# A change to a kernel

A Trainium2 kernel in Tile for eight cores. Each change is traced through the code before it is run; then its result is given, and at the end why.

## The inputs

From the reference program:

~~~python
kernel_name = 'mk_adj_ffn_d1_adj_r2_bdda69'
~~~

The reference program's inputs, by name, type and shape, before any split over the cores:

~~~text
x: bfloat16 [8192, 128]
adj: bfloat16 [8192, 8192]
L0_gnn_gcn_w: bfloat16 [128, 128]
L0_gnn_gcn_b: bfloat16 [128]
L0_gnn_ln_g: bfloat16 [128]
L0_gnn_ln_b: bfloat16 [128]
L0_gnn_w_in: bfloat16 [128, 512]
L0_gnn_conv_w: bfloat16 [256, 4]
L0_gnn_conv_b: bfloat16 [256]
L0_gnn_w_xp: bfloat16 [256, 40]
L0_gnn_w_dt: bfloat16 [8, 256]
L0_gnn_b_dt: bfloat16 [256]
L0_gnn_A_log: bfloat16 [256, 16]
L0_gnn_D_skip: bfloat16 [256]
L0_gnn_w_out: bfloat16 [256, 128]
L0_ffn_W_ih: bfloat16 [512, 128]
L0_ffn_W_hh: bfloat16 [512, 128]
L0_ffn_b_ih: bfloat16 [512]
L0_ffn_b_hh: bfloat16 [512]
L0_ffn_W_lin: bfloat16 [2, 128]
L0_ffn_b_lin: bfloat16 [2]
L0_ffn_fw_att: bfloat16 [1, 128]
L0_ffn_bw_att: bfloat16 [1, 128]
~~~

## The kernel

This version passes the check below. Parts that the changes do not touch are left out, as marked.

~~~python
import numpy as np
import concourse.bass as bass
from concourse import masks, mybir
A = mybir.ActivationFunctionType
O = mybir.AluOpType
BF = mybir.dt.bfloat16
F32 = mybir.dt.float32
G8 = [list(range(8))]
P = 128
NSEG = 4
NITER = 6
LAG = 4
RATE = 2.25
LOAD_HOPS = 5
ADJ_BUFS = 5
GATES = (0, 3, 1, 2)
EXP_LN = "natural_log_exp_and_others"
def input_shard_spec():
    return {}
class Kernel:
    def __init__(self, tc, ins, outs):
        self.tc, self.nc, self.ins, self.out = tc, tc.nc, ins, outs[0]
    def load_x(self, wp):
        nc = self.nc
        self.xo = wp.tile([P, NSEG, 2, P], BF, name="xo")
        xv = self.ins["x"].rearrange("(s r j p) d -> s p r j d", s=NSEG, r=8, j=2)
        for s in range(NSEG):
            (nc.sync, nc.scalar)[s % 2].dma_start(
                out=self.xo[:, s],
                in_=xv[s][:, bass.ds(self.pid, 1)].rearrange("p r j d -> p (r j) d"),
            )
        self.ident = wp.tile([P, P], BF, name="ident")
        masks.make_identity(nc, self.ident[:])
        self.eps = wp.tile([P, 1], F32, name="eps")
        nc.gpsimd.memset(self.eps[:], 1e-5)
        nc.scalar.preload_act_table_set(EXP_LN)
        self.rows_in = wp.tile([16, P], BF, name="rows_in")
        nc.gpsimd.memset(self.rows_in[:], 0.0)
        self.ones_row = wp.tile([1, 512], BF, name="ones_row")
    def load_consts(self, wp):
        nc, ins = self.nc, self.ins
        g = lambda k: ins["L0_gnn_" + k]
        f = lambda k: ins["L0_ffn_" + k]
        def get(q, name, shape, src, dtype=BF):
            t = wp.tile(shape, dtype, name=name)
            q.dma_start(out=t[:] if len(src.shape) == len(shape) else t[:].rearrange("p a b -> p (a b)"), in_=src)
            return t
        sy, po = nc.sync, nc.gpsimd
        row = lambda ap: ap.unsqueeze(0)
        self.gcn_w = get(sy, "gcn_w", [P, P], g("gcn_w")[:, :])
        self.gcn_b = get(sy, "gcn_b", [1, P], row(g("gcn_b")[:]))
        po.memset(self.ones_row[:], 1.0)
        R = self.rows_in
        sy.dma_start(out=R[0:1], in_=row(g("ln_g")[:]))
        sy.dma_start(out=R[1:2], in_=row(g("ln_b")[:]))
        sy.dma_start(out=R[2:4], in_=g("D_skip").rearrange("(m p) -> m p", p=P))
        sy.dma_start(out=R[4:5], in_=f("fw_att")[:, :])
        sy.dma_start(out=R[5:6], in_=f("bw_att")[:, :])
        sy.dma_start(out=R[6:8], in_=f("W_lin")[:, :])
        flat = g("A_log").rearrange("c n -> (c n)")
        for m in range(2):
            sy.dma_start(
                out=R[8 + 2 * m : 10 + 2 * m],
                in_=flat[bass.ds(self.pid * 256 + m * 2048, 256)].rearrange("(h l) -> h l", h=2),
            )
        self.w_in = get(sy, "w_in", [P, 512], g("w_in")[:, :])
        self.cw = get(
            sy, "cw", [P, 256, 4], g("conv_w")[:, :].rearrange("c k -> (c k)").unsqueeze(0).to_broadcast([P, 1024])
        )
        self.w_xp = get(po, "w_xp", [P, 2, 40], g("w_xp").rearrange("(m p) k -> p m k", p=P))
        self.w_dt = get(po, "w_dt", [8, 256], g("w_dt")[:, :])
        self.conv_row = get(po, "conv_row", [1, 256], row(g("conv_b")[:]))
        self.dt_row = get(po, "dt_row", [1, 256], row(g("b_dt")[:]))
        oh = np.zeros((32, 4, 8, 16), np.float32)
        for t in range(4):
            for c in range(8):
                oh[8 * t + c, t, c, :] = 1.0
        tab = nc.inline_tensor(oh.reshape(32, 512), name="oh_tab")
        self.oh = get(po, "oh", [32, 4, P], tab[:, :])
        tab = nc.inline_tensor(
            np.ascontiguousarray(oh.reshape(32, 4, 128).transpose(2, 1, 0)).reshape(128, 128), name="ohT_tab"
        )
        self.ohT = get(po, "ohT", [P, 4, 32], tab[:, :])
        self.w_out = get(po, "w_out", [P, 2, P], g("w_out").rearrange("(m p) d -> p m d", p=P))
        self.wih = get(po, "wih", [P, 4, P], f("W_ih").rearrange("(g p) d -> p g d", p=P))
        self.whh = get(po, "whh", [P, 4, P], f("W_hh").rearrange("(g p) d -> p g d", p=P))
        self.lb2 = wp.tile([2, 512], BF, name="lb2")
        po.dma_start(out=self.lb2[0:1], in_=row(f("b_ih")[:]))
        po.dma_start(out=self.lb2[1:2], in_=row(f("b_hh")[:]))
        self.blin = get(po, "blin", [P, 2], row(f("b_lin")[:]).to_broadcast([P, 2]))
        n = np.arange(32)
        before = (n[None, None, :] < (np.arange(4)[None, :] * 8 + np.arange(8)[:, None])[:, :, None]).astype(np.float32)
        tab = nc.inline_tensor(before.reshape(8, 128), name="before_tab")
        self.before = get(po, "before", [P, 4, 32], tab[bass.ds(self.pid, 1), :].to_broadcast([P, P]), F32)
    def prep_vectors(self, wp, pp):
        nc = self.nc
        ps = pp.tile([P, 8, P], BF, name="tp")
        nc.tensor.transpose(ps[:, 0, 0:16], self.rows_in[:], self.ident[0:16, 0:16])
        self.vec = wp.tile([P, 16], F32, name="vec")
        nc.scalar.activation(self.vec[:], ps[:, 0, 0:16], A.Copy)
        place = dict(ln_g=(0, 1), ln_b=(1, 1), D=(2, 2), fw=(4, 1), bw=(5, 1), W0=(6, 1), W1=(7, 1), alog=(8, 4))
        self.v = {k: self.vec[:, a : a + w] for k, (a, w) in place.items()}
    def prep_weights(self, wp, pp):
        nc = self.nc
        w_xp = self.w_xp
        self.wk = wp.tile([P, 4, 256], BF, name="wk")
        nc.vector.tensor_mul(
            self.wk[:],
            self.w_in[:, 0:256].unsqueeze(1).to_broadcast([P, 4, 256]),
            self.cw[:].rearrange("p c k -> p k c"),
        )
        ps = pp.tile([P, 8, P], BF, name="tp")
        for m in range(2):
            nc.tensor.transpose(ps[0:8, m], w_xp[:, m, 0:8], self.ident[:])
        xpT = wp.tile([8, 2, P], BF, name="xpT")
        nc.vector.tensor_copy(xpT[:], ps[0:8, 0:2])
        self.wc = wp.tile([P, 2, 256], BF, name="wc")
        pw = pp.tile([P, 512], F32, name="misc", bufs=1)
        for m in range(2):
            nc.tensor.matmul(pw[:, m * 256 : m * 256 + 256], xpT[:, m], self.w_dt[:], start=True, stop=True)
        nc.vector.tensor_copy(self.wc[:].rearrange("p m c -> p (m c)"), pw[:])
        self.Aneg = wp.tile([P, 4], F32, name="Aneg")
        nc.scalar.activation(self.Aneg[:], self.v["alog"], A.Exp)
        nc.vector.tensor_scalar(self.Aneg[:], self.Aneg[:], -1.0, None, O.mult)
    def prep_lstm(self, wp, pp):
        nc = self.nc
        self.wihT = wp.tile([P, 4, P], BF, name="wihT")
        self.whhT = wp.tile([P, 4, P], BF, name="whhT")
        for src, dst in ((self.wih, self.wihT), (self.whh, self.whhT)):
            ps = pp.tile([P, 8, P], BF, name="tp")
            for k in range(4):
                nc.tensor.transpose(ps[:, k], src[:, GATES[k]], self.ident[:])
            nc.scalar.activation(dst[:], ps[:, 0:4], A.Copy)
        e = nc.gpsimd
        self.ones2 = wp.tile([2, 512], BF, name="ones2")
        e.memset(self.ones2[:], 1.0)
        self.thr = wp.tile([P, 1], F32, name="thr")
        e.tensor_sub(self.thr[:], self.blin[:, 0:1], self.blin[:, 1:2])
        self.fmb = wp.tile([P, 1], F32, name="fmb")
        e.tensor_sub(self.fmb[:], self.v["fw"], self.v["bw"])
        nfw = wp.tile([P, 1], F32, name="nfw")
        e.tensor_scalar(nfw[:], self.v["fw"], -1.0, None, O.mult)
        self.diag = {}
        for key, sc in (("2", 2.0), ("nfw", nfw[:]), ("fmb", self.fmb[:])):
            t = wp.tile([P, P], BF, name="diag" + key)
            e.tensor_scalar(t[:], self.ident[:], sc, None, O.mult)
            self.diag[key] = t
        self.W1c = wp.tile([P, P], BF, name="W1c")
        e.tensor_copy(self.W1c[:], self.v["W1"].to_broadcast([P, P]))
        self.W0c = wp.tile([P, P], BF, name="W0c")
        e.tensor_scalar(self.W0c[:], self.v["W0"].to_broadcast([P, P]), -1.0, None, O.mult)
    def rstd(self, out, var):
        nc = self.nc
        nc.scalar.activation(out, var, A.Ln, bias=self.eps[:])
        nc.scalar.activation(out, out, A.Exp, scale=-0.5)
    def norm_x(self, sp, dst):
        nc, tc = self.nc, self.tc
        mine = sp.tile([P, 8, P], BF, name="xn_mine", bufs=1)
        mv = sp.tile([P, 8, 2], F32, name="mv", bufs=1)
        rs = sp.tile([P, 8], F32, name="rs8", bufs=1)
        with tc.collective(replica_groups=G8, shared_outs=[dst[:]], sems=1) as cc:
            (r,) = cc.sems
            n = 0
            for h in range(2):
                sl = slice(4 * h, 4 * h + 4)
                for i in range(4 * h, 4 * h + 4):
                    st = sp.tile([P, 6], F32, name="st", bufs=4)
                    nc.vector.bn_stats(st[:], self.xo[:, i // 2, i % 2])
                    nc.vector.bn_aggr(mv[:, i], st[:])
                self.rstd(rs[:, sl], mv[:, sl, 1])
            for h in range(2):
                sl = slice(4 * h, 4 * h + 4)
                for i in range(4 * h, 4 * h + 4):
                    (nc.gpsimd if i % 4 == 3 else nc.vector).tensor_scalar(
                        mine[:, i], self.xo[:, i // 2, i % 2], mv[:, i, 0:1], rs[:, i : i + 1], O.subtract, O.mult
                    )
                n += cc.remote_dma_broadcast_einops(
                    dst[:, :, sl], mine[:, sl], remote_sem=r, repeat="R p i d -> S p R i d"
                )
            cc.wait_inc(r, n, acquire=[dst[:]])
    def load_adj(self, n):
        if n >= 32:
            return
        s, j, hf = n // 8, n // 4 % 2, n % 4
        av = self.ins["adj"].rearrange("(s r j p) k -> s j r p k", s=NSEG, r=8, j=2)
        raw = self.pools["adj"].tile([P, 16, P], BF, name="raw")
        self.nc.sync.dma_start(
            out=raw[:].rearrange("p t k -> p (t k)"),
            in_=av[s][j][bass.ds(self.pid, 1), :, hf * 2048 : hf * 2048 + 2048].rearrange("r p k -> (r p) k"),
        )
        self.raws[n] = raw
    def adj_stream(self):
        nc = self.nc
        pp = self.pools["psum"]
        aT = {}
        todo = []
        def mm(q):
            b, hf = q // 4, q % 4
            if hf == 0:
                self.agg[b] = pp.tile([P, P], F32, name="agg", bufs=1)
            for k in range(16):
                nc.tensor.matmul(
                    self.agg[b][:], self.xn[:, k // 2, hf * 2 + k % 2], aT[q][:, k],
                    start=hf + k == 0, stop=hf == 3 and k == 15,
                )
            del aT[q]
            if hf == 3:
                aggT = self.pools["work"].tile([P, P], BF, name="aggT")
                nc.scalar.activation(aggT[:], self.agg.pop(b)[:], A.Copy)
                self.chains.append(self.rows(b, aggT))
        for q in range(32):
            raw = self.raws.pop(q)
            aT[q] = self.pools["adjT"].tile([P, 16, P], BF, name="aT")
            for i in range(2):
                ps = pp.tile([P, 8, P], BF, name="tp")
                for k in range(8):
                    nc.tensor.transpose(ps[:, k], raw[:, i * 8 + k], self.ident[:])
                if (q * 2 + i) % self.split == self.split - 1:
                    nc.vector.tensor_copy(aT[q][:, i * 8 : i * 8 + 8], ps[:])
                else:
                    nc.scalar.activation(aT[q][:, i * 8 : i * 8 + 8], ps[:], A.Copy)
                if i == 1:
                    self.load_adj(q + ADJ_BUFS)
                    todo.append(q)
                if len(todo) > LAG:
                    mm(todo.pop(0))
                if todo and q >= 2 * LAG and len(todo) > 1:
                    mm(todo.pop(0))
                yield
        while todo:
            mm(todo.pop(0))
            yield
    def rows(self, b, aggT):
        nc = self.nc
        sp, pp = self.pools["work"], self.pools["psum"]
        s, j = b // 2, b % 2
        if j == 0:
            self.hT[s] = self.pools["seg"].tile([P, 4 + 256], BF, name="hT")
        hT = self.hT[s]
        yield
        yield from self.take("misc")
        hp = pp.tile([P, 512], F32, name="misc", bufs=1)
        nc.tensor.matmul(hp[:, 0:P], aggT[:], self.gcn_w[:], start=True, stop=False)
        nc.tensor.matmul(hp[:, 0:P], self.ones_row[:, 0:P], self.gcn_b[:], start=False, stop=True)
        hr = sp.tile([P, P], F32, name="hr")
        nc.scalar.activation(hr[:], hp[:, 0:P], A.Relu)
        self.locks.discard("misc")
        yield
        st = sp.tile([P, 6], F32, name="st", bufs=4)
        mv = sp.tile([P, 2], F32, name="mv1")
        nc.vector.bn_stats(st[:], hr[:])
        nc.vector.bn_aggr(mv[:], st[:])
        rs = sp.tile([P, 1], F32, name="rs1")
        self.rstd(rs[:], mv[:, 1:2])
        yield
        hn = sp.tile([P, P], BF, name="hn")
        nc.vector.tensor_scalar(hn[:], hr[:], mv[:, 0:1], rs[:], O.subtract, O.mult)
        yield
        ps = pp.tile([P, 8, P], BF, name="tp")
        nc.tensor.transpose(ps[:, 0], hn[:], self.ident[:])
        nc.vector.tensor_scalar(
            hT[:, 4 + j * P : 4 + j * P + P], ps[:, 0], self.v["ln_g"], self.v["ln_b"], O.mult, O.add
        )
        if j == 1:
            self.chains.append(self.front(s))
        yield
    def take(self, key):
        while key in self.locks:
            yield
        self.locks.add(key)
    def front(self, s):
        nc, tc = self.nc, self.tc
        sp, pp, seg = self.pools["work"], self.pools["psum"], self.pools["seg"]
        yield from self.take("front")
        hT = self.hT.pop(s)
        edge = seg.tile([P, 9, 4], BF, name="edge")
# ... lines 277 to 286 left out
        sz = seg.tile([P, 2, 256], BF, name="sz")
        u = sp.tile([P, 2, 256], BF, name="u")
        flat = lambda t: t[:].rearrange("p m t -> p (m t)")
        zp = pp.tile([P, 512], F32, name="fr")
# ... lines 291 to 301 left out
        xc = pp.tile([P, 512], F32, name="fr")
# ... lines 303 to 312 left out
        dp = pp.tile([P, 512], F32, name="fr")
# ... lines 314 to 318 left out
        bc = pp.tile([P, 512], F32, name="fr")
        for k in range(2):
            nc.tensor.matmul(bc[0:32, 0:256], self.w_xp[:, k, 8:40], u[:, k], start=k == 0, stop=k == 1)
        sf = sp.tile([P, 512], F32, name="sf", bufs=1)
        nc.vector.tensor_scalar(sf[:], dp[:], 30.0, None, O.min)
        bcs = sp.tile([32, 256], BF, name="bcs")
        nc.vector.tensor_copy(bcs[:], bc[0:32, 0:256])
        yield
        nc.scalar.activation(sf[:], sf[:], A.Exp)
        nc.scalar.activation(sf[:], sf[:], A.Ln, bias=1.0)
        yield
        dd = sp.tile([P, 2, 2, 256], BF, name="dd")
        half = lambda t: t[:].rearrange("p (m t) -> p m t", m=2)
        nc.vector.tensor_tensor(dd[:, :, 0], half(sf), half(dp), O.max)
        nc.vector.tensor_mul(dd[:, :, 1], dd[:, :, 0], u[:])
        uds = seg.tile([P, 2, 256], BF, name="uds")
        rx = self.pools["dram"].tile([32, 2, 8, 256], BF, name="rx")
        bca = self.pools["dram"].tile([32, 8, 256], BF, name="bca")
        with tc.collective(replica_groups=G8, shared_outs=[rx[:], bca[:]], sems=1) as cc:
            (sem,) = cc.sems
            n = 0
# ... lines 340 to 353 left out
        for _ in range(LOAD_HOPS):
            yield
        self.loaded.add(s)
    def load_scan(self, s):
        nc = self.nc
        rx, bca, _, _ = self.ready[s]
        sp = self.pools["scan"]
        T = 2048
        dt = sp.tile([32, T], BF, name="dt")
        nc.sync.dma_start(out=dt[:], in_=rx[:, 0].rearrange("c r t -> c (r t)"))
        rep = {}
        for key, lo in (("B", 0), ("C", 16)):
            rep[key] = sp.tile([P, T], BF, name=key + "rep")
            nc.sync.dma_start(
                out=rep[key][:],
                in_=bca[lo : lo + 16].rearrange("n r t -> n (r t)").unsqueeze(0).to_broadcast([8, 16, T]),
            )
            if key == "B":
                self.load_dtu(s, 0)
        self.reps[s] = (dt, rep)
    def load_dtu(self, s, t):
        rx = self.ready[s][0]
        dtu = self.pools["scan"].tile([P, 2048], BF, name="dtu")
        self.nc.sync.dma_start(
            out=dtu[:],
            in_=rx[8 * t : 8 * t + 8, 1].rearrange("c r t -> c (r t)").unsqueeze(1).to_broadcast([8, 16, 2048]),
        )
        self.dtus[s, t] = dtu
    def decays(self, s, t, half):
        nc = self.nc
        dt = self.reps[s][0]
        if half == 0:
            self.dAs[s, t] = self.pools["scan"].tile([P, 2048], F32, name="dA")
        dA = self.dAs[s, t]
        for c in range(2 * half, 2 * half + 2):
            ps = self.pools["psum"].tile([P, 512], F32, name="rep")
            nc.tensor.matmul(ps[:], self.oh[:, t], dt[:, c * 512 : c * 512 + 512], start=True, stop=True)
            nc.scalar.activation(dA[:, c * 512 : c * 512 + 512], ps[:], A.Exp, scale=self.Aneg[:, t : t + 1])
    def scan_step(self, s, t, c):
        nc = self.nc
        sp = self.pools["scan"]
        dA, dtu, rep = self.dAs[s, t], self.dtus[s, t], self.reps[s][1]
        if c == 0:
            self.h = sp.tile([P, 2048], BF, name="h")
            self.chs.setdefault(s, []).append(sp.tile([P, 2048], BF, name="hc", bufs=6))
        h, hc = self.h, self.chs[s][t]
        sl = slice(c * 1024, c * 1024 + 1024)
        nc.vector.tensor_mul(dtu[:, sl], dtu[:, sl], rep["B"][:, sl])
        init = h[:, 1023:1024] if c else (0.0 if s == 0 else self.state[:, t : t + 1])
        nc.vector.tensor_tensor_scan(h[:, sl], dA[:, sl], dtu[:, sl], init, O.mult, O.add)
        if c == 1 and s < NSEG - 1:
            nc.gpsimd.tensor_copy(self.state[:, t : t + 1], h[:, 2047:2048])
        nc.gpsimd.tensor_mul(hc[:, sl], h[:, sl], rep["C"][:, sl])
        ns, nt = (s, t + 1) if t < 3 else (s + 1, 0)
        if c == 0 and t < 3:
            self.load_dtu(s, t + 1)
        if ns in self.loaded and ((ns, nt) not in self.dAs or c == 1):
            for half in (range(2) if c == 1 and (ns, nt) not in self.dAs else (c,)):
                self.decays(ns, nt, half)
    def back(self, s):
        nc, tc = self.nc, self.tc
        sp, pp, seg = self.pools["work"], self.pools["psum"], self.pools["seg"]
        _, _, sz, uds = self.ready.pop(s)
# ... lines 417 to 419 left out
        yp = pp.tile([P, 512], F32, name="misc", bufs=1)
# ... lines 421 to 427 left out
        ys = sp.tile([P, 8, 2, 32], BF, name="ys")
        nc.scalar.activation(ys[:].rearrange("p r j c -> p (r j c)"), yp[:], A.Copy)
        self.locks.discard("misc")
        yT = sp.tile([P, 8, 2, 32], BF, name="yT")
# ... lines 432 to 441 left out
        tmp = sp.tile([P, 2, 2, P], BF, name="tmp", bufs=1)
# ... lines 443 to 449 left out
        ps = pp.tile([P, 8, P], BF, name="tp")
# ... lines 451 to 453 left out
        y2 = sp.tile([P, 2, 256], BF, name="y2")
        yv = ps[:, 0:4].rearrange("p (m j) t -> p m (j t)", m=2)
        nc.vector.tensor_mul(y2[:], yv, sz[:])
        nc.vector.tensor_add(y2[:], y2[:], uds[:])
        yield
        both = sp.tile([P, 2, 2, P], BF, name="both")
        yield from self.take("misc")
        x2 = pp.tile([P, 512], F32, name="misc", bufs=1)
        mv = sp.tile([P, 2, 2], F32, name="mv2")
        rs = sp.tile([P, 2], F32, name="rs2")
        for j in range(2):
# ... lines 465 to 468 left out
            st = sp.tile([P, 6], F32, name="st", bufs=4)
            nc.vector.bn_stats(st[:], xj)
            nc.vector.bn_aggr(mv[:, j], st[:])
        self.rstd(rs[:], mv[:, :, 1])
        yield
        nc.scalar.activation(both[:, 0], x2[:, 0:256].rearrange("p (j d) -> p j d", j=2), A.Copy)
        for j in range(2):
            nc.vector.tensor_scalar(
                both[:, 1, j], x2[:, j * P : j * P + P], mv[:, j, 0:1], rs[:, j : j + 1], O.subtract, O.mult
            )
        self.locks.discard("misc")
        yield
        ps = pp.tile([P, 8, P], BF, name="tp")
# ... lines 482 to 486 left out
        dst = self.x2all[:, :, s * 2048 : s * 2048 + 2048].rearrange("p v (r t) -> p v r t", r=8)
        with tc.collective(replica_groups=G8, shared_outs=[dst], sems=1) as cc:
            (sem,) = cc.sems
            n = cc.remote_dma_broadcast_einops(dst, snd, remote_sem=sem, repeat="R p v t -> S p v R t")
            cc.wait_inc(sem, n, acquire=[dst])
        yield
    def lstm(self, lp, pp):
        nc, tc = self.nc, self.tc
        G = pp.tile([P, 2, 4, 512], F32, name="G", bufs=1)
# ... lines 496 to 499 left out
        for it in range(NITER):
            E = lp.tile([P, 40, 2], F32, name="E", bufs=2)
            nc.gpsimd.memset(E[:, 0:1], 0.0)
            for hf in range(2):
# ... lines 504 to 515 left out
                io = lp.tile([P, 2, 512], BF, name="io")
                sf = lp.tile([P, 512], F32, name="sf")
                tg = lp.tile([P, 512], BF, name="tg")
# ... lines 519 to 522 left out
                c = lp.tile([P, 2, 256], F32, name="c")
# ... lines 524 to 527 left out
                th = lp.tile([P, 2, 256], BF, name="th")
                nc.scalar.activation(th[:], c[:], A.Tanh)
                H = lp.tile([P, 2, 256], BF, name="H%d" % hf)
                nc.vector.tensor_mul(H[:], th[:], two(io[:, 1]))
                D = lp.tile([P, 2, 257], BF, name="D%d" % hf)
# ... lines 533 to 538 left out
                snd = lp.tile([P, 2, 2], F32, name="snd%d" % hf)
# ... lines 540 to 542 left out
                with tc.collective(replica_groups=G8, shared_outs=[dst], sems=1) as cc:
                    (sem,) = cc.sems
                    n = cc.remote_dma_broadcast_einops(dst, snd[:], remote_sem=sem, repeat="R p s v -> S p s R v")
                    cc.wait_inc(sem, n, acquire=[dst])
                old = bnd[hf]
                bnd[hf] = lp.tile([P, 2, 2], F32, name="bnd%d" % hf)
# ... lines 549 to 558 left out
    def attention(self, lp, pp):
        nc, tc = self.nc, self.tc
        w = lp.tile([P, 4, 256], BF, name="w", bufs=1)
        inc = lp.tile([P, 4, 256], BF, name="inc", bufs=1)
        tot = lp.tile([P, 4], F32, name="tot", bufs=1)
        one = lp.tile([P, 256], BF, name="one", bufs=1)
        nc.gpsimd.memset(one[:], 1.0)
        for hf in range(2):
            H = self.H[hf]
            ps = pp.tile([P, 2, 256], F32, name="lg", bufs=2)
# ... lines 569 to 575 left out
        tots = lp.tile([P, 4, 8], F32, name="tots", bufs=1)
# ... lines 577 to 581 left out
        m8 = lp.tile([P, 4, 32], F32, name="m8", bufs=1)
        nc.vector.tensor_mul(m8[:], tv.unsqueeze(1).to_broadcast([P, 4, 32]), self.before[:])
        off = lp.tile([P, 4], F32, name="off", bufs=1)
        al = lp.tile([P, 1], F32, name="al", bufs=1)
# ... lines 586 to 589 left out
        cb = lp.tile([P, 4, P], BF, name="cb", bufs=1)
        nc.vector.tensor_copy(cb[:], off[:].unsqueeze(2).to_broadcast([P, 4, P]))
        po = pp.tile([P, 4, 2, P], F32, name="po", bufs=1)
        res = lp.tile([P, 4, 2, P], BF, name="res", bufs=1)
        for s in range(4):
            H = self.H[s // 2][:, s % 2]
# ... lines 596 to 608 left out
        fin = lp.tile([P, 4, 8, 2 * P], BF, name="fin", bufs=1)
# ... lines 610 to 619 left out
    def hop(self):
        for g in list(self.chains):
            if next(g, "end") == "end":
                self.chains.remove(g)
    def pipeline(self, wp, pp):
        adj = self.adj_stream()
        self.split = 2
        n = 0
        while 0 not in self.loaded:
            next(adj, None)
            if n == 5:
                self.prep_vectors(wp, pp)
            if n == 8:
                self.prep_weights(wp, pp)
            self.hop()
            n += 1
        self.split = 4
        self.decays(0, 0, 0)
        self.decays(0, 0, 1)
        credit = 0.0
        for s in range(NSEG):
            while s not in self.loaded:
                next(adj, None)
                self.hop()
            if (s, 0) not in self.dAs:
                self.decays(s, 0, 0)
                self.decays(s, 0, 1)
            for t in range(4):
                for c in range(2):
                    self.scan_step(s, t, c)
                    for _ in range(3):
                        self.hop()
                        credit += RATE / 3
                        if credit >= 1.0:
                            credit -= 1.0
                            next(adj, None)
            if s == 0:
                self.prep_lstm(wp, pp)
            self.chains.append(self.back(s))
        while self.chains:
            self.hop()
    def run(self):
        nc, tc = self.nc, self.tc
        self.pid = nc.partition_id()
        self.vpid = self.gpid = self.pid
        self.chains, self.locks, self.loaded, self.agg = [], set(), set(), {}
        self.raws, self.hT, self.ready, self.reps, self.dtus, self.dAs, self.chs = {}, {}, {}, {}, {}, {}, {}
        with tc.sbuf_pool(name="w", bufs=1) as wp, tc.tile_pool(name="keep", bufs=1, space=bass.MemoryType.DRAM) as kp:
            self.x2all = kp.tile([P, 2, 8192], BF, name="x2all")
            self.xT = wp.tile([P, NSEG, 2, 256], BF, name="xT")
            self.state = wp.tile([P, 4], F32, name="state")
            with (
                tc.sbuf_pool(name="xn", bufs=1) as xp,
                tc.sbuf_pool(name="adj", bufs=ADJ_BUFS) as ap,
                tc.sbuf_pool(name="adjT", bufs=6) as atp,
                tc.sbuf_pool(name="work", bufs=2) as sp,
                tc.sbuf_pool(name="seg", bufs=3) as seg,
                tc.sbuf_pool(name="scan", bufs=2) as scp,
                tc.tile_pool(name="dram", bufs=2, space=bass.MemoryType.DRAM) as dp,
                tc.psum_pool(name="ps", bufs=2) as pp,
                tc.manual_schedule(),
            ):
                self.pools = dict(adj=ap, adjT=atp, work=sp, seg=seg, scan=scp, dram=dp, psum=pp)
                self.xn = xp.tile([P, 8, 8, P], BF, name="xn")
                self.load_x(wp)
                for n in range(ADJ_BUFS):
                    self.load_adj(n)
                self.norm_x(sp, self.xn)
                self.load_consts(wp)
                self.pipeline(wp, pp)
            with tc.sbuf_pool(name="lstm", bufs=2) as lp:
                with tc.psum_pool(name="ps2", bufs=1) as pp, tc.manual_schedule():
                    self.lstm(lp, pp)
                with tc.psum_pool(name="ps3", bufs=1) as pp:
                    self.attention(lp, pp)
def kernel(tc, ins, outs):
    Kernel(tc, ins, outs).run()
~~~

## The check

Each version is built for the chip and then run in the instruction-level simulator with its race detector on. The run must end, and the outputs must be finite and agree with the reference within bounds. A version can fail by a data race, a semaphore race, a deadlock, NaN or inf, wrong values, a read of memory that it has not written, or a refusal by the build. The simulator fills memory that was never written with NaN and refuses most reads of bytes that still belong to an earlier tile. Tile gives a tile its slot at its first write; tiles of one tag take their slots in the order in which the code first writes them, while other ready work may be reordered; a deadlock over slots is found when the kernel is built.

## Change 1, to the kernel above

~~~diff
--- before.py
+++ after.py
@@ -5,14 +5,16 @@
 O = mybir.AluOpType
 BF = mybir.dt.bfloat16
 F32 = mybir.dt.float32
+U32 = mybir.dt.uint32
 G8 = [list(range(8))]
 P = 128
 NSEG = 4
 NITER = 6
-LAG = 4
 RATE = 2.25
-LOAD_HOPS = 5
-ADJ_BUFS = 5
+LOAD_HOPS = 6
+DVE_HOP = 3
+ADJ_BUFS = 3
+ON_PE = [False] * 8 + [True] * 8
 GATES = (0, 3, 1, 2)
 EXP_LN = "natural_log_exp_and_others"
 def input_shard_spec():
@@ -22,13 +24,14 @@
         self.tc, self.nc, self.ins, self.out = tc, tc.nc, ins, outs[0]
     def load_x(self, wp):
         nc = self.nc
+        self.xl = wp.tile([P, 2, 2, 2, P], BF, name="xl")
+        xv = self.ins["x"].rearrange("(h p r f) d -> p r h (f d)", h=2, p=P, r=8)
+        for h in range(2):
+            (nc.sync, nc.scalar)[h].dma_start(
+                out=self.xl[:, h].rearrange("p b e d -> p (b e d)"),
+                in_=xv[:, bass.ds(self.pid, 1), h].rearrange("p o f -> p (o f)"),
+            )
         self.xo = wp.tile([P, NSEG, 2, P], BF, name="xo")
-        xv = self.ins["x"].rearrange("(s r j p) d -> s p r j d", s=NSEG, r=8, j=2)
-        for s in range(NSEG):
-            (nc.sync, nc.scalar)[s % 2].dma_start(
-                out=self.xo[:, s],
-                in_=xv[s][:, bass.ds(self.pid, 1)].rearrange("p r j d -> p (r j) d"),
-            )
         self.ident = wp.tile([P, P], BF, name="ident")
         masks.make_identity(nc, self.ident[:])
         self.eps = wp.tile([P, 1], F32, name="eps")
@@ -37,40 +40,44 @@
         self.rows_in = wp.tile([16, P], BF, name="rows_in")
         nc.gpsimd.memset(self.rows_in[:], 0.0)
         self.ones_row = wp.tile([1, 512], BF, name="ones_row")
-    def load_consts(self, wp):
-        nc, ins = self.nc, self.ins
+    def fetch(self, q, name, shape, src, dtype=BF):
+        t = self.wp.tile(shape, dtype, name=name)
+        q.dma_start(out=t[:] if len(src.shape) == len(shape) else t[:].rearrange("p a b -> p (a b)"), in_=src)
+        return t
+    def load_consts_early(self):
+        nc, ins, get = self.nc, self.ins, self.fetch
         g = lambda k: ins["L0_gnn_" + k]
         f = lambda k: ins["L0_ffn_" + k]
-        def get(q, name, shape, src, dtype=BF):
-            t = wp.tile(shape, dtype, name=name)
-            q.dma_start(out=t[:] if len(src.shape) == len(shape) else t[:].rearrange("p a b -> p (a b)"), in_=src)
-            return t
-        sy, po = nc.sync, nc.gpsimd
         row = lambda ap: ap.unsqueeze(0)
-        self.gcn_w = get(sy, "gcn_w", [P, P], g("gcn_w")[:, :])
-        self.gcn_b = get(sy, "gcn_b", [1, P], row(g("gcn_b")[:]))
-        po.memset(self.ones_row[:], 1.0)
+        ac, po = nc.scalar, nc.gpsimd
         R = self.rows_in
-        sy.dma_start(out=R[0:1], in_=row(g("ln_g")[:]))
-        sy.dma_start(out=R[1:2], in_=row(g("ln_b")[:]))
-        sy.dma_start(out=R[2:4], in_=g("D_skip").rearrange("(m p) -> m p", p=P))
-        sy.dma_start(out=R[4:5], in_=f("fw_att")[:, :])
-        sy.dma_start(out=R[5:6], in_=f("bw_att")[:, :])
-        sy.dma_start(out=R[6:8], in_=f("W_lin")[:, :])
+        self.gcn_w = get(ac, "gcn_w", [P, P], g("gcn_w")[:, :])
+        self.gcn_b = get(ac, "gcn_b", [1, P], row(g("gcn_b")[:]))
+        ac.dma_start(out=R[0:1], in_=row(g("ln_g")[:]))
+        ac.dma_start(out=R[1:2], in_=row(g("ln_b")[:]))
+        ac.dma_start(out=R[2:4], in_=g("D_skip").rearrange("(m p) -> m p", p=P))
+        ac.dma_start(out=R[4:5], in_=f("fw_att")[:, :])
+        ac.dma_start(out=R[5:6], in_=f("bw_att")[:, :])
+        ac.dma_start(out=R[6:8], in_=f("W_lin")[:, :])
         flat = g("A_log").rearrange("c n -> (c n)")
         for m in range(2):
-            sy.dma_start(
+            ac.dma_start(
                 out=R[8 + 2 * m : 10 + 2 * m],
                 in_=flat[bass.ds(self.pid * 256 + m * 2048, 256)].rearrange("(h l) -> h l", h=2),
             )
-        self.w_in = get(sy, "w_in", [P, 512], g("w_in")[:, :])
-        self.cw = get(
-            sy, "cw", [P, 256, 4], g("conv_w")[:, :].rearrange("c k -> (c k)").unsqueeze(0).to_broadcast([P, 1024])
-        )
+        self.w_in = get(po, "w_in", [P, 512], g("w_in")[:, :])
+        self.cw = get(po, "cw", [1, 1024], row(g("conv_w")[:, :].rearrange("c k -> (c k)")))
         self.w_xp = get(po, "w_xp", [P, 2, 40], g("w_xp").rearrange("(m p) k -> p m k", p=P))
         self.w_dt = get(po, "w_dt", [8, 256], g("w_dt")[:, :])
         self.conv_row = get(po, "conv_row", [1, 256], row(g("conv_b")[:]))
         self.dt_row = get(po, "dt_row", [1, 256], row(g("b_dt")[:]))
+    def load_consts_late(self):
+        nc, ins, get = self.nc, self.ins, self.fetch
+        g = lambda k: ins["L0_gnn_" + k]
+        f = lambda k: ins["L0_ffn_" + k]
+        row = lambda ap: ap.unsqueeze(0)
+        po = nc.gpsimd
+        po.memset(self.ones_row[:], 1.0)
         oh = np.zeros((32, 4, 8, 16), np.float32)
         for t in range(4):
             for c in range(8):
@@ -82,16 +89,22 @@
         )
         self.ohT = get(po, "ohT", [P, 4, 32], tab[:, :])
         self.w_out = get(po, "w_out", [P, 2, P], g("w_out").rearrange("(m p) d -> p m d", p=P))
+        xv = ins["x"].rearrange("(s r j p) d -> s p r j d", s=NSEG, r=8, j=2)
+        for s in range(NSEG):
+            po.dma_start(
+                out=self.xo[:, s],
+                in_=xv[s][:, bass.ds(self.gpid, 1)].rearrange("p r j d -> p (r j) d"),
+            )
         self.wih = get(po, "wih", [P, 4, P], f("W_ih").rearrange("(g p) d -> p g d", p=P))
         self.whh = get(po, "whh", [P, 4, P], f("W_hh").rearrange("(g p) d -> p g d", p=P))
-        self.lb2 = wp.tile([2, 512], BF, name="lb2")
+        self.lb2 = self.wp.tile([2, 512], BF, name="lb2")
         po.dma_start(out=self.lb2[0:1], in_=row(f("b_ih")[:]))
         po.dma_start(out=self.lb2[1:2], in_=row(f("b_hh")[:]))
         self.blin = get(po, "blin", [P, 2], row(f("b_lin")[:]).to_broadcast([P, 2]))
         n = np.arange(32)
         before = (n[None, None, :] < (np.arange(4)[None, :] * 8 + np.arange(8)[:, None])[:, :, None]).astype(np.float32)
         tab = nc.inline_tensor(before.reshape(8, 128), name="before_tab")
-        self.before = get(po, "before", [P, 4, 32], tab[bass.ds(self.pid, 1), :].to_broadcast([P, P]), F32)
+        self.before = get(po, "before", [P, 4, 32], tab[bass.ds(self.gpid, 1), :].to_broadcast([P, P]), F32)
     def prep_vectors(self, wp, pp):
         nc = self.nc
         ps = pp.tile([P, 8, P], BF, name="tp")
@@ -104,11 +117,16 @@
         nc = self.nc
         w_xp = self.w_xp
         self.wk = wp.tile([P, 4, 256], BF, name="wk")
-        nc.vector.tensor_mul(
-            self.wk[:],
-            self.w_in[:, 0:256].unsqueeze(1).to_broadcast([P, 4, 256]),
-            self.cw[:].rearrange("p c k -> p k c"),
-        )
+        for h in range(2):
+            cs = pp.tile([P, 512], F32, name="rep")
+            nc.tensor.matmul(
+                cs[:], self.ones_row[:, 0:P], self.cw[:, h * 512 : h * 512 + 512], start=True, stop=True
+            )
+            nc.vector.tensor_mul(
+                self.wk[:, :, h * P : h * P + P],
+                self.w_in[:, h * P : h * P + P].unsqueeze(1).to_broadcast([P, 4, P]),
+                cs[:].rearrange("p (c k) -> p k c", k=4),
+            )
         ps = pp.tile([P, 8, P], BF, name="tp")
         for m in range(2):
             nc.tensor.transpose(ps[0:8, m], w_xp[:, m, 0:8], self.ident[:])
@@ -155,6 +173,8 @@
         nc.scalar.activation(out, out, A.Exp, scale=-0.5)
     def norm_x(self, sp, dst):
         nc, tc = self.nc, self.tc
+        xl = self.xl[:].rearrange("p h b e d -> p (h b e) d")
+        dv = dst[:].rearrange("p h (r b) e d -> p h r (b e d)", r=8)
         mine = sp.tile([P, 8, P], BF, name="xn_mine", bufs=1)
         mv = sp.tile([P, 8, 2], F32, name="mv", bufs=1)
         rs = sp.tile([P, 8], F32, name="rs8", bufs=1)
@@ -165,70 +185,98 @@
                 sl = slice(4 * h, 4 * h + 4)
                 for i in range(4 * h, 4 * h + 4):
                     st = sp.tile([P, 6], F32, name="st", bufs=4)
-                    nc.vector.bn_stats(st[:], self.xo[:, i // 2, i % 2])
+                    nc.vector.bn_stats(st[:], xl[:, i])
                     nc.vector.bn_aggr(mv[:, i], st[:])
                 self.rstd(rs[:, sl], mv[:, sl, 1])
             for h in range(2):
                 sl = slice(4 * h, 4 * h + 4)
                 for i in range(4 * h, 4 * h + 4):
                     (nc.gpsimd if i % 4 == 3 else nc.vector).tensor_scalar(
-                        mine[:, i], self.xo[:, i // 2, i % 2], mv[:, i, 0:1], rs[:, i : i + 1], O.subtract, O.mult
+                        mine[:, i], xl[:, i], mv[:, i, 0:1], rs[:, i : i + 1], O.subtract, O.mult
                     )
                 n += cc.remote_dma_broadcast_einops(
-                    dst[:, :, sl], mine[:, sl], remote_sem=r, repeat="R p i d -> S p R i d"
+                    dv[:, h], mine[:, sl].rearrange("p i d -> p (i d)"), remote_sem=r, repeat="R p f -> S p R f"
                 )
             cc.wait_inc(r, n, acquire=[dst[:]])
     def load_adj(self, n):
-        if n >= 32:
+        if n >= 16:
             return
-        s, j, hf = n // 8, n // 4 % 2, n % 4
-        av = self.ins["adj"].rearrange("(s r j p) k -> s j r p k", s=NSEG, r=8, j=2)
-        raw = self.pools["adj"].tile([P, 16, P], BF, name="raw")
-        self.nc.sync.dma_start(
-            out=raw[:].rearrange("p t k -> p (t k)"),
-            in_=av[s][j][bass.ds(self.pid, 1), :, hf * 2048 : hf * 2048 + 2048].rearrange("r p k -> (r p) k"),
-        )
+        nc = self.nc
+        s, j, h = n // 4, n // 2 % 2, n % 2
+        cols = slice(h * 4096, h * 4096 + 4096)
+        raw = self.pools["adj"].tile([P, 4096], BF, name="raw")
+        if ON_PE[n]:
+            av = self.ins["adj"].rearrange("(s r j p) k -> s j r p k", s=NSEG, r=8, j=2)
+            nc.sync.dma_start(
+                out=raw[:], in_=av[s][j][bass.ds(self.pid, 1), :, cols].rearrange("r p k -> (r p) k")
+            )
+        else:
+            av = self.ins["adj"].rearrange("(s r j g p) k -> s j r p g k", s=NSEG, r=8, j=2, g=4)
+            for a in range(4):
+                lo = h * 4096 + a * 1024
+                nc.sync.dma_start(
+                    out=raw[32 * a : 32 * a + 32].rearrange("p (g k) -> p g k", g=4),
+                    in_=av[s][j][bass.ds(self.pid, 1), :, :, lo : lo + 1024].rearrange("r p g k -> (r p) g k"),
+                )
         self.raws[n] = raw
     def adj_stream(self):
         nc = self.nc
         pp = self.pools["psum"]
-        aT = {}
         todo = []
-        def mm(q):
-            b, hf = q // 4, q % 4
-            if hf == 0:
-                self.agg[b] = pp.tile([P, P], F32, name="agg", bufs=1)
-            for k in range(16):
-                nc.tensor.matmul(
-                    self.agg[b][:], self.xn[:, k // 2, hf * 2 + k % 2], aT[q][:, k],
-                    start=hf + k == 0, stop=hf == 3 and k == 15,
-                )
-            del aT[q]
-            if hf == 3:
-                aggT = self.pools["work"].tile([P, P], BF, name="aggT")
-                nc.scalar.activation(aggT[:], self.agg.pop(b)[:], A.Copy)
-                self.chains.append(self.rows(b, aggT))
-        for q in range(32):
-            raw = self.raws.pop(q)
-            aT[q] = self.pools["adjT"].tile([P, 16, P], BF, name="aT")
-            for i in range(2):
-                ps = pp.tile([P, 8, P], BF, name="tp")
+        def products(count):
+            for _ in range(count):
+                if not todo:
+                    return
+                n, aT, i = todo.pop(0)
+                blk, h = n // 2, n % 2
+                if h + i == 0:
+                    self.agg[blk] = pp.tile([P, P], F32, name="agg", bufs=1)
                 for k in range(8):
-                    nc.tensor.transpose(ps[:, k], raw[:, i * 8 + k], self.ident[:])
-                if (q * 2 + i) % self.split == self.split - 1:
-                    nc.vector.tensor_copy(aT[q][:, i * 8 : i * 8 + 8], ps[:])
-                else:
-                    nc.scalar.activation(aT[q][:, i * 8 : i * 8 + 8], ps[:], A.Copy)
-                if i == 1:
-                    self.load_adj(q + ADJ_BUFS)
-                    todo.append(q)
-                if len(todo) > LAG:
-                    mm(todo.pop(0))
-                if todo and q >= 2 * LAG and len(todo) > 1:
-                    mm(todo.pop(0))
-                yield
+                    b, e = i * 4 + k // 2, k % 2
+                    if ON_PE[n]:
+                        moving = aT[:, (2 * b + e) * P : (2 * b + e) * P + P]
+                    else:
+                        moving = aT[:].rearrange("p (g b r e) -> p b e g r", g=4, b=16, r=32)[:, b, e]
+                    nc.tensor.matmul(
+                        self.agg[blk][:], self.xn[:, h, b, e], moving,
+                        start=h + i + k == 0, stop=h == 1 and i == 3 and k == 7,
+                    )
+                if h == 1 and i == 3:
+                    aggT = self.pools["work"].tile([P, P], BF, name="aggT")
+                    nc.scalar.activation(aggT[:], self.agg.pop(blk)[:], A.Copy)
+                    self.chains.append([0, self.rows(blk, aggT)])
+        for n in range(16):
+            raw = self.raws.pop(n)
+            aT = self.pools["adjT"].tile([P, 4096], BF, name="aT")
+            if ON_PE[n]:
+                rv = raw[:].rearrange("p (k b e) -> p b e k", b=16, e=2)
+                for i in range(4):
+                    ps = pp.tile([P, 8, P], BF, name="tp")
+                    for k in range(8):
+                        nc.tensor.transpose(ps[:, k], rv[:, i * 4 + k // 2, k % 2], self.ident[:])
+                    nc.scalar.activation(
+                        aT[:, i * 1024 : i * 1024 + 1024], ps[:].rearrange("p k r -> p (k r)"), A.Copy
+                    )
+                    if i == 3:
+                        self.load_adj(n + ADJ_BUFS)
+                    todo.append((n, aT, i))
+                    if len(todo) > 4:
+                        products(len(todo) - 4)
+                    yield
+            else:
+                for i in range(2):
+                    sl = slice(i * 2048, i * 2048 + 2048)
+                    nc.vector.transpose(
+                        out=aT[:, sl].bitcast(U32).rearrange("p (q r) -> p q r", r=32),
+                        in_=raw[:, sl].bitcast(U32).rearrange("p (g c b) -> p g b c", g=2, c=32),
+                    )
+                    if i == 1:
+                        self.load_adj(n + ADJ_BUFS)
+                    products(2)
+                    yield
+                todo += [(n, aT, i) for i in range(4)]
         while todo:
-            mm(todo.pop(0))
+            products(2)
             yield
     def rows(self, b, aggT):
         nc = self.nc
@@ -250,19 +298,20 @@
         mv = sp.tile([P, 2], F32, name="mv1")
         nc.vector.bn_stats(st[:], hr[:])
         nc.vector.bn_aggr(mv[:], st[:])
+        yield DVE_HOP
         rs = sp.tile([P, 1], F32, name="rs1")
         self.rstd(rs[:], mv[:, 1:2])
         yield
         hn = sp.tile([P, P], BF, name="hn")
         nc.vector.tensor_scalar(hn[:], hr[:], mv[:, 0:1], rs[:], O.subtract, O.mult)
-        yield
+        yield DVE_HOP
         ps = pp.tile([P, 8, P], BF, name="tp")
         nc.tensor.transpose(ps[:, 0], hn[:], self.ident[:])
-        nc.vector.tensor_scalar(
-            hT[:, 4 + j * P : 4 + j * P + P], ps[:, 0], self.v["ln_g"], self.v["ln_b"], O.mult, O.add
+        nc.scalar.activation(
+            hT[:, 4 + j * P : 4 + j * P + P], ps[:, 0], A.Identity, bias=self.v["ln_b"], scale=self.v["ln_g"]
         )
         if j == 1:
-            self.chains.append(self.front(s))
+            self.chains.append([0, self.front(s)])
         yield
     def take(self, key):
         while key in self.locks:
@@ -322,8 +371,8 @@
         sf = sp.tile([P, 512], F32, name="sf", bufs=1)
         nc.vector.tensor_scalar(sf[:], dp[:], 30.0, None, O.min)
         bcs = sp.tile([32, 256], BF, name="bcs")
-        nc.vector.tensor_copy(bcs[:], bc[0:32, 0:256])
-        yield
+        nc.scalar.activation(bcs[:], bc[0:32, 0:256], A.Copy)
+        yield DVE_HOP
         nc.scalar.activation(sf[:], sf[:], A.Exp)
         nc.scalar.activation(sf[:], sf[:], A.Ln, bias=1.0)
         yield
@@ -331,6 +380,7 @@
         half = lambda t: t[:].rearrange("p (m t) -> p m t", m=2)
         nc.vector.tensor_tensor(dd[:, :, 0], half(sf), half(dp), O.max)
         nc.vector.tensor_mul(dd[:, :, 1], dd[:, :, 0], u[:])
+        yield DVE_HOP
         uds = seg.tile([P, 2, 256], BF, name="uds")
         rx = self.pools["dram"].tile([32, 2, 8, 256], BF, name="rx")
         bca = self.pools["dram"].tile([32, 8, 256], BF, name="bca")
@@ -389,25 +439,34 @@
             ps = self.pools["psum"].tile([P, 512], F32, name="rep")
             nc.tensor.matmul(ps[:], self.oh[:, t], dt[:, c * 512 : c * 512 + 512], start=True, stop=True)
             nc.scalar.activation(dA[:, c * 512 : c * 512 + 512], ps[:], A.Exp, scale=self.Aneg[:, t : t + 1])
+    def inputs(self, s, t, c):
+        dtu, B = self.dtus[s, t], self.reps[s][1]["B"]
+        sl = slice(c * 1024, c * 1024 + 1024)
+        self.nc.vector.tensor_mul(dtu[:, sl], dtu[:, sl], B[:, sl])
     def scan_step(self, s, t, c):
         nc = self.nc
         sp = self.pools["scan"]
+        if (s, t, c) not in self.multiplied:
+            self.inputs(s, t, c)
         dA, dtu, rep = self.dAs[s, t], self.dtus[s, t], self.reps[s][1]
         if c == 0:
             self.h = sp.tile([P, 2048], BF, name="h")
             self.chs.setdefault(s, []).append(sp.tile([P, 2048], BF, name="hc", bufs=6))
+            if t < 3:
+                self.load_dtu(s, t + 1)
         h, hc = self.h, self.chs[s][t]
         sl = slice(c * 1024, c * 1024 + 1024)
-        nc.vector.tensor_mul(dtu[:, sl], dtu[:, sl], rep["B"][:, sl])
+        ns, nt = (s, t) if c == 0 else (s, t + 1) if t < 3 else (s + 1, 0)
+        if ns in self.loaded:
+            self.inputs(ns, nt, 1 - c)
+            self.multiplied.add((ns, nt, 1 - c))
         init = h[:, 1023:1024] if c else (0.0 if s == 0 else self.state[:, t : t + 1])
         nc.vector.tensor_tensor_scan(h[:, sl], dA[:, sl], dtu[:, sl], init, O.mult, O.add)
         if c == 1 and s < NSEG - 1:
             nc.gpsimd.tensor_copy(self.state[:, t : t + 1], h[:, 2047:2048])
         nc.gpsimd.tensor_mul(hc[:, sl], h[:, sl], rep["C"][:, sl])
         ns, nt = (s, t + 1) if t < 3 else (s + 1, 0)
-        if c == 0 and t < 3:
-            self.load_dtu(s, t + 1)
-        if ns in self.loaded and ((ns, nt) not in self.dAs or c == 1):
+        if ns in self.loaded:
             for half in (range(2) if c == 1 and (ns, nt) not in self.dAs else (c,)):
                 self.decays(ns, nt, half)
     def back(self, s):
@@ -455,7 +514,7 @@
         yv = ps[:, 0:4].rearrange("p (m j) t -> p m (j t)", m=2)
         nc.vector.tensor_mul(y2[:], yv, sz[:])
         nc.vector.tensor_add(y2[:], y2[:], uds[:])
-        yield
+        yield DVE_HOP
         both = sp.tile([P, 2, 2, P], BF, name="both")
         yield from self.take("misc")
         x2 = pp.tile([P, 512], F32, name="misc", bufs=1)
@@ -469,6 +528,7 @@
             st = sp.tile([P, 6], F32, name="st", bufs=4)
             nc.vector.bn_stats(st[:], xj)
             nc.vector.bn_aggr(mv[:, j], st[:])
+        yield DVE_HOP
         self.rstd(rs[:], mv[:, :, 1])
         yield
         nc.scalar.activation(both[:, 0], x2[:, 0:256].rearrange("p (j d) -> p j d", j=2), A.Copy)
@@ -477,7 +537,7 @@
                 both[:, 1, j], x2[:, j * P : j * P + P], mv[:, j, 0:1], rs[:, j : j + 1], O.subtract, O.mult
             )
         self.locks.discard("misc")
-        yield
+        yield DVE_HOP
         ps = pp.tile([P, 8, P], BF, name="tp")
         for j in range(2):
             for v in range(2):
@@ -618,24 +678,28 @@
             in_=fin[:].rearrange("p s r f -> p (s r) f"),
         )
     def hop(self):
-        for g in list(self.chains):
-            if next(g, "end") == "end":
-                self.chains.remove(g)
+        for e in list(self.chains):
+            e[0] -= 1
+            if e[0] <= 0:
+                w = next(e[1], "end")
+                if w == "end":
+                    self.chains.remove(e)
+                else:
+                    e[0] = (w if self.scanning else 1) if w else 1
     def pipeline(self, wp, pp):
         adj = self.adj_stream()
-        self.split = 2
+        self.scanning = False
         n = 0
         while 0 not in self.loaded:
             next(adj, None)
+            if n == 3:
+                self.load_consts_late()
+                self.prep_vectors(wp, pp)
             if n == 5:
-                self.prep_vectors(wp, pp)
-            if n == 8:
                 self.prep_weights(wp, pp)
             self.hop()
             n += 1
-        self.split = 4
-        self.decays(0, 0, 0)
-        self.decays(0, 0, 1)
+        self.scanning = True
         credit = 0.0
         for s in range(NSEG):
             while s not in self.loaded:
@@ -655,13 +719,15 @@
                             next(adj, None)
             if s == 0:
                 self.prep_lstm(wp, pp)
-            self.chains.append(self.back(s))
+            self.chains.append([0, self.back(s)])
+        self.scanning = False
         while self.chains:
             self.hop()
     def run(self):
         nc, tc = self.nc, self.tc
         self.pid = nc.partition_id()
         self.vpid = self.gpid = self.pid
+        self.multiplied = set()
         self.chains, self.locks, self.loaded, self.agg = [], set(), set(), {}
         self.raws, self.hT, self.ready, self.reps, self.dtus, self.dAs, self.chs = {}, {}, {}, {}, {}, {}, {}
         with tc.sbuf_pool(name="w", bufs=1) as wp, tc.tile_pool(name="keep", bufs=1, space=bass.MemoryType.DRAM) as kp:
@@ -671,7 +737,7 @@
             with (
                 tc.sbuf_pool(name="xn", bufs=1) as xp,
                 tc.sbuf_pool(name="adj", bufs=ADJ_BUFS) as ap,
-                tc.sbuf_pool(name="adjT", bufs=6) as atp,
+                tc.sbuf_pool(name="adjT", bufs=3) as atp,
                 tc.sbuf_pool(name="work", bufs=2) as sp,
                 tc.sbuf_pool(name="seg", bufs=3) as seg,
                 tc.sbuf_pool(name="scan", bufs=2) as scp,
@@ -680,12 +746,13 @@
                 tc.manual_schedule(),
             ):
                 self.pools = dict(adj=ap, adjT=atp, work=sp, seg=seg, scan=scp, dram=dp, psum=pp)
-                self.xn = xp.tile([P, 8, 8, P], BF, name="xn")
+                self.xn = xp.tile([P, 2, 16, 2, P], BF, name="xn")
+                self.wp = wp
                 self.load_x(wp)
+                self.load_consts_early()
                 for n in range(ADJ_BUFS):
                     self.load_adj(n)
                 self.norm_x(sp, self.xn)
-                self.load_consts(wp)
                 self.pipeline(wp, pp)
             with tc.sbuf_pool(name="lstm", bufs=2) as lp:
                 with tc.psum_pool(name="ps2", bufs=1) as pp, tc.manual_schedule():
~~~

### Trace

1. Hunks in order.
- Constants: LAG and `self.split` go; `ADJ_BUFS = 3`, `DVE_HOP = 3`, `LOAD_HOPS = 6` and `ON_PE` arrive.
- `load_x`: new tile `xl`; `xo` is filled later.
- Constants split into early and late loads; `cw` becomes `[1, 1024]`.
- `prep_weights`: broadcasts `cw` through PE into tag `rep`.
- `norm_x`: new token order, `xn` is `[P, 2, 16, 2, P]`.
- `load_adj`/`adj_stream`: 16 tiles of 4096 columns, eight by DVE transpose, eight by PE.
- `rows`, `front`, `back`: numeric yields, two ops moved to ScalarE.
- `scan_step`: `inputs` hoisted, `load_dtu` earlier, `multiplied` set.
- `hop`, `pipeline`, `run`: chains become `[count, generator]`; `adjT` has 3 slots.

2. Does the new token order agree between x and adj? `"(h p r f) d"` with 8192 tokens gives f = 4, so token = 4096h + 32p + 4r + f, with f = 2b + e. In `dv`, `(r b)` makes B = 2r + b. So `xn[p, h, B, e]` is token 4096h + 32p + 2B + e. `dv[:, h]` is [P, 8, 512], and `mine[:, sl]` flattens to [P, 512], matching `"R p f -> S p R f"`. The trailing (b e d) is contiguous.

3. PE path: `"p (k b e) -> p b e k"` has column 32k + 2b + e, so partition k after the transpose is the same token as in `xn`. Slot 8i + k equals `2 * b + e` for b = 4i + k//2, e = k%2. First i = 0, k = 0 gives 0; last i = 3, k = 7 gives 31. It agrees.

4. DVE path: partition 32a + p of `raw` holds four runs g of 1024 columns from 4096h + 1024a, for row 32g + p. As uint32, each run is 512 words indexed 16c + b. Transposing 32x32 within quadrant a puts c on partition 32a + c, and word (16G + b)·32 + r holds the pair e = 0, 1. `"p (g b r e) -> p b e g r"` reads exactly that. The token is 4096h + 32(32a + c) + 2b + e, equal to `xn` at partition 32a + c. The result is [p, 4, 32], 128 rows in order.

5. Is that transpose legal? The Trainium skill's VectorE page gives it as 32x32 blocks, SBUF to SBUF, which fits. Source is [P, 2, 16, 32], destination [P, 32, 32], equal counts of 1024. Whether the builder wants equal ranks, or uint32 passes bitwise, is something the Trainium skill does not say; neither is a shown fault. The moving operand has 128 columns against `agg` [P, P], also equal in count.

6. Accumulation: `start=h + i + k == 0` holds once per block; stop is at h = 1, i = 3, k = 7. `agg` has one slot, and the Copy is emitted before the next block's first matmul. This keeps one group open in its bank.

7. Slots of `aT` and `raw`. Trips 0 and 1 handle n = 0; at trip 2 `todo` gains four, and trips 2 and 3 take two each. So n = 0 finishes at trip 3, and `aT` 3 is first written at trip 6. For n = 8, five entries exceed 4, so one is taken per trip, finishing n = 7 during n = 8. For n = 15, the remainder drains after the loop. At most two tiles are live against 3. `load_adj(n + ADJ_BUFS)` follows the last read of raw n in both branches. No cycle arises.

8. Early readers. Block 0 reaches `rows` at trip 5; `load_consts_late` (memset of `ones_row`) and `prep_vectors` ran at n = 3, `prep_weights` at n = 5 after them. `self.wp` is set before `load_x`, `gpid` at the start of `run`. `xo` is written in the late load; `norm_x` now reads only `xl`. Any reader of `xo` in the partly omitted `back` is much later.

9. `prep_weights`: ones [1, 128] by `cw` [1, 512] fills one 2 KiB bank. Half h covers channels 128h to 128h + 127, and `"p (c k) -> p k c"` matches `wk[:, :, h*P...]`. One PSUM input only. PSUM tags stay tp 2, misc 1, agg 1, fr 2, rep 2: eight banks.

10. ScalarE `Identity` with bias `ln_b` and scale `ln_g` computes scale·in + bias, as the ScalarE page of the Trainium skill states; both are fp32 [P, 1]. `bcs` by ACT reads PSUM and writes SBUF, legal.

11. `hop`: every printed append now uses a list of two; a bare yield gives None and count 1. `take` yields None. Removal is of the right entry because generators differ.

12. Multiplications counted: step (0,0,0) does `inputs(0,0,0)`, loads dtu 1, then `inputs(0,0,1)`. Step (0,0,1) skips its own, does `inputs(0,1,0)`. Step (0,3,1) does segment 1's first half only if loaded; otherwise step (1,0,0) does it. Last, (3,3,1) finds segment 4 absent. Each half is multiplied once. Decays: halves 0 and 1 on c = 0 and 1, or both at c = 1 when the first was missed; each `dA` is whole before its scan.

13. Could `dtu` (2 slots) deadlock? `inputs(s, t+1, 0)` now precedes the scan (s,t,1) on VectorE. If dtu (s+1,0) already holds the other slot, the load of (s,t+1) needs the slot of (s,t), freed only after that scan. In that case a strictly ordered queue would wait on itself. This needs `load_scan(s+1)` before `load_dtu(s, 3)` is emitted. The call to `load_scan` and any gate on it lie in the omitted part of `front`. If it comes after (s,3) is loaded, (s+1,0) takes the slot of (s,2), whose scan ends before; no cycle. The printed lines do not decide it; it stays open as a possibility.

14. Chain pacing: a `rows` chain takes about nine hops while scanning, and a PE block arrives every eight trips, about eleven hops. `hr`, `hn` and `aggT` with two slots suffice. Before scanning, blocks come at least four trips apart with six-hop chains, so at most two overlap.

15. Space: raw goes from 20 to 24 KiB, `aT` stays 24, `xl` adds 2 KiB, so growth is about 6 KiB. The total cannot be formed.

16. Weighing: no certain fault found. The riskiest new access is the DVE-transposed `aT` read by the matmul, closed by the `"p (g b r e) -> p b e g r"` view; the leading possible fault is the slot cycle of step 13, a build-time deadlock. The forecast is that the version should pass.

Verdict before the run: it passes the check (chance of passing: 62 in 100).

### Result

The version deadlocked.

~~~text
concourse.bass_interp.DeadlockException: Deadlock detected!
Tile dA_1280 (needed by I-1283, InstActivation from kernel.py::441) is waiting for a slot of tag 'dA' (without tag= or offset=, a tile's tag is its name) of pool 'scan' (bufs=2); all of that tag's slots are held by dA_1020, dA_1152.
Tile rep_1331 (needed by I-1332, InstMatmult from kernel.py::440) is waiting for a slot of tag 'rep' (without tag= or offset=, a tile's tag is its name) of pool 'ps' (bufs=2); all of that tag's slots are held by rep_1281, rep_1284.
Tile dtu_1147 (needed by I-1148, InstDMACopy from kernel.py::427) is waiting for a slot of tag 'dtu' (without tag= or offset=, a tile's tag is its name) of pool 'scan' (bufs=2); all of that tag's slots are held by dtu_1015, dtu_1122.
If the tiles on a line above must be live at the same time, raise bufs= for their tag or give some of them another tag.
Core 0, ins I-1198, InstTensorTensor from kernel.py::445 deadlocked waiting for instruction I-1148, InstDMACopy from kernel.py::427 to complete in instruction I-1198
Core 0, ins I-1199, InstTensorScalarPtr from kernel.py::464 deadlocked waiting for instruction I-1198, InstTensorTensor from kernel.py::445 to start in instruction I-1199
Core 0, ins I-1200, InstTensorCopy from kernel.py::466 deadlocked waiting for instruction I-1199, InstTensorScalarPtr from kernel.py::464 to complete in instruction I-1200
Core 0, ins I-1201, InstTensorTensor from kernel.py::467 deadlocked waiting for instruction I-1199, InstTensorScalarPtr from kernel.py::464 to complete in instruction I-1201
Core 0, ins I-1201, InstTensorTensor from kernel.py::467 deadlocked waiting for instruction I-1200, InstTensorCopy from kernel.py::466 to start in instruction I-1201
Core 0, ins I-1219, InstDMACopy from kernel.py::210 deadlocked waiting for instruction I-1148, InstDMACopy from kernel.py::427 to start in instruction I-1219
[cut]
~~~

## Trying a fix

Step 13's cycle: likely dtu_1015 is (s,t), dtu_1122 is (s+1,0) and dtu_1147 is (s,t+1). I-1198 queues before scan I-1199, which must free dtu_1015. Gating this early multiply closes it; a third dtu slot would cost 4 KiB. Message cut.

~~~diff
--- before.py
+++ after.py
@@ -458,5 +458,5 @@
         sl = slice(c * 1024, c * 1024 + 1024)
         ns, nt = (s, t) if c == 0 else (s, t + 1) if t < 3 else (s + 1, 0)
-        if ns in self.loaded:
+        if ns in self.loaded and (c == 0 or t == 3 or (s + 1, 0) not in self.dtus):
             self.inputs(ns, nt, 1 - c)
             self.multiplied.add((ns, nt, 1 - c))
~~~

Once the next segment's first dtu is emitted, the multiply of (s,t+1) follows scan (s,t,1), so its load gets the freed slot. The `multiplied` test still makes each half multiply once, and no space is added. The dA and rep waits should clear with the scan. Remaining risks are a hidden fault in the left-out chain lines, an early load of segment s+2, or wrong values from the uint32 transpose; passing is more likely. Chance of passing: 80 in 100.

The patched version passed the check.

The pass confirms that moving the early multiply removes this deadlock. The patched version was not run on a chip. The patch cures the fault for the check. It gives up, for each (s,t+1) with t below 3 once (s+1,0) is listed in `dtus`, the multiply placed ahead of scan (s,t,1). The other place to mend is the early `load_dtu(s, 0)` in `load_scan`. "No space is added" holds; whether a third slot would fit was not tried. The call of `load_scan` is left out, so the reading of dtu_1122 as (s+1,0) is not printed directly. The new condition changes the order only where (s+1,0) is in `dtus`, c is 1 and t is below 3, so the pass bears that reading out.

## Why change 1 failed

The rule that decides the case: a tile of a full tag waits for the last reader of an older one, and that reader must not stand behind a use of the waiting tile on the same in-order engine. It comes from the two slots of `dtu`, the first writes in code order and the engine order that the message prints. In the kernel before change 1 the same early load existed, but (s, t+1) was multiplied only after scan (s, t, 1), so the slot came free.

On a chip. The build stops while the instructions are being ordered, so no program exists and nothing reaches a chip.

The trace in hindsight. Step 13 derived the exact ring, then left it open with "The printed lines do not decide it", and step 16 turned that into a pass. It allowed that the early load might fall after (s, 3) is loaded.

The printed code spoke against relying on that. `load_scan` takes (s+1, 0) unconditionally under `if key == "B":`, and `scan_step` reads `self.reps` once `ns in self.loaded`. `self.loaded.add(s)` follows `LOAD_HOPS` yields in `front`, and `pipeline` calls `self.hop()` three times after every half step, whatever t is. No printed test ties the load to t == 3, and at c == 0 with t == 3 the test `if ns in self.loaded:` before `decays` admits a next segment that was loaded ahead of its turn.

The arithmetic of steps 3, 4, 7, 9 and 15 holds on recount. Step 12 checked that each half is multiplied once, which holds in the patched version too, but not that its load could have a slot at the new place.

To carry over. When a change hoists a consumer of a prefetched tile ahead of the last reader of an older tile on the same in-order engine, count the tag's slots with every other prefetch of that tag held at its earliest possible moment.
